# A change to a kernel

A Trainium2 kernel in raw Bass. Each change is traced through the code before it is run; then its result is given, and at the end why.

## The inputs

From the reference program:

~~~python
kernel_name = 'mk_gnn_resnorm_d1_gnn_r16_65e711'
~~~

The reference program's inputs, by name, type and shape:

~~~text
x: float32 [3125, 128]
src: int32 [100000]
dst: int32 [100000]
L0_gnn_ln1_g: float32 [2, 128]
L0_gnn_ln1_b: float32 [2, 128]
L0_gnn_Wl: float32 [2, 128, 256]
L0_gnn_bl: float32 [2, 256]
L0_gnn_Wr: float32 [2, 128, 256]
L0_gnn_br: float32 [2, 256]
L0_gnn_att: float32 [2, 2, 128]
L0_gnn_gat_b: float32 [2, 256]
L0_gnn_proj_W: float32 [2, 256, 128]
L0_gnn_proj_b: float32 [2, 128]
L0_gnn_ln2_g: float32 [2, 128]
L0_gnn_ln2_b: float32 [2, 128]
L0_gnn_W1: float32 [2, 128, 512]
L0_gnn_b1: float32 [2, 512]
L0_gnn_W2: float32 [2, 512, 128]
L0_gnn_b2: float32 [2, 128]
~~~

## The kernel

This version passes the check below. Parts that the changes do not touch are left out, as marked.

~~~python
from contextlib import ExitStack
from functools import partial
import concourse.bass as bass
from concourse import mybir
F32 = mybir.dt.float32
BF16 = mybir.dt.bfloat16
I32 = mybir.dt.int32
I16 = mybir.dt.int16
ALU = mybir.AluOpType
ACT = mybir.ActivationFunctionType
AX = mybir.AxisListType.X
P = 128
N, D, H, L, MLP, E = 3125, 128, 2, 2, 512, 100000
HD = H * D
EPS = 1e-5
SLOPE = 0.2
K = 2
UE = K * P
NU = -(-E // UE)
W = 32
HW = H * W
# ... lines 22 to 28 stand in the diff
TABW = 512
TJ = -(-E // (P * P))
EFULL = (TJ - 1) * P * P
ETILES = (E - EFULL) // P
EREST = E - EFULL - ETILES * P
NUP = TJ * P // K
RC = D + 2
XC = HD + H
MASK = 2.0 ** 100
FLOOR = -1e19
FRESH = -1e20
UT = 5
assert NT % UT == 0 and GROUPS % 2 == 1 and 2 * HALVES * RING <= TABW
def gnn(nc, x, src, dst, ln1_g, ln1_b, Wl, bl, Wr, br, att, gat_b, proj_W, proj_b, ln2_g, ln2_b, W1, b1,
        W2, b2, out):
    table = nc.dram_tensor("table", (NT * P, H * RC), F32, kind="Internal").ap()
    xr_split = nc.dram_tensor("xr_split", (3, NT * P, XC), BF16, kind="Internal").ap()
    edges_d = [nc.dram_tensor(f"edges_d{i}", (NUP, UE), I32, kind="Internal").ap() for i in range(2)]
    rel_d = nc.dram_tensor("rel_d", (TABW * UE,), I16, kind="Internal").ap()
    tabs_d = nc.dram_tensor("tabs_d", (TABW,), I32, kind="Internal").ap()
    fresh_d = nc.dram_tensor("fresh_d", (TABW,), F32, kind="Internal").ap()
    with ExitStack() as ctx:
        def sb(name, shape, dt):
            return ctx.enter_context(nc.sbuf_tensor(name, shape, dt))
        ident = sb("ident", [P, P], F32)
        ones = sb("ones", [P, P], F32)
        win_col = sb("win_col", [3 * W, 1], F32)
        src_t = sb("src_t", [P, TABW, K], I32)
        rel_s = sb("rel_s", [P, TABW // P, UE], F32)
        mask_sel = sb("mask_sel", [3 * W, HW], BF16)
        fresh = sb("fresh", [HW, TABW], F32)
        tab_b = sb("tab_b", [1, TABW], I32)
        tab_b0 = sb("tab_b0", [1, TABW], I32)
        flag_row = sb("flag_row", [1, TABW], I32)
        next_w = sb("next_w", [P, 1], F32)
        back_w = sb("back_w", [P, 1], F32)
# ... lines 65 to 71 stand in the diff
        xr3 = sb("xr3", [3 * W, NB, XC], BF16)
        psum_z = [ctx.enter_context(nc.psum_tensor(f"psum{i}", [P, 512], F32)) for i in range(8)]
        sems = []
        def end_phase():
            nc.gpsimd.dma_reset(range(sems[0].num, sems[-1].num + 1))
            nc.gpsimd.sem_clear(range(sems[0].num, sems[-1].num + 1))
            nc.all_engine_barrier()
            sems.clear()
        names = [0]
        def scratch(build, *args):
            names[0] += 1
            with ExitStack() as inner:
                def sbi(name, shape, dt):
                    return inner.enter_context(nc.sbuf_tensor(f"{name}_{names[0]}", shape, dt))
                with ExitStack() as si:
                    def semi(name):
                        sems.append(si.enter_context(nc.semaphore(f"{name}_{names[0]}")))
                        return sems[-1]
                    build(nc, sbi, semi, psum_z, *args)
                    end_phase()
        scratch(setup, dict(x=x, src=src, dst=dst, edges_d=edges_d, tabs_d=tabs_d, fresh_d=fresh_d, ident=ident,
                            ones=ones, mask_sel=mask_sel, win_col=win_col, src_t=src_t, rel_s=rel_s, fresh=fresh,
                            tab_b0=tab_b0, flag_row=flag_row, next_w=next_w, back_w=back_w, n_pass_t=n_pass_t,
                            eps_t=eps_t, xs=xs))
        n_pass = nc.values_load(n_pass_t[0:1, 0:1], min_val=1, max_val=NB)
        wlr = sb("wlr", [P, 2 * HD], F32)
        blr = sb("blr", [P, 2 * HD], F32)
        att_row = sb("att_row", [P, HD], F32)
        att08 = sb("att08", [P, HD], F32)
        gcol = sb("gcol", [P, 4], F32)
        gat_col = sb("gat_col", [P, H], F32)
        b1_col = sb("b1_col", [P, 4], F32)
        pw = sb("pw", [P, H, P], F32)
        w1 = sb("w1", [P, MLP], F32)
        w2 = sb("w2", [P, MLP // P, P], F32)
        pb_row = sb("pb_row", [P, P], F32)
        b2_row = sb("b2_row", [P, P], F32)
        wts = dict(wlr=wlr, blr=blr, att_row=att_row, gcol=gcol, gat_col=gat_col, b1_col=b1_col, pw=pw, w1=w1,
# ... lines 110 to 116 stand in the diff
        with nc.Fori(0, L) as layer:
            scratch(project_nodes, wts, st, layer)
            with nc.Fori(0, n_pass) as _:
                scratch(lay_out_steps, st)
                scratch(edge_pass, st)
            scratch(update_nodes, wts, st)
        scratch(finish, st, x, out)
def setup(nc, sb, sem, ps, g):
    lists_in = sem("lists_in")
    pads = sem("pads")
    consts = sem("consts")
    id_zero = sem("id_zero")
    rows_out = sem("rows_out")
    marks = sem("marks")
    spread = sem("spread")
    units_ready = sem("units_ready")
    steps_in = sem("steps_in")
    src_cast = sem("src_cast")
# ... lines 135 to 140 left out
    J = TABW // P
    dst_d = sb("dst_d", [P, TJ, P], I32)
    nxt_d = sb("nxt_d", [P, TJ, P], I32)
    src_d = sb("src_d", [P, TJ, P], I32)
# ... lines 145 to 147 left out
    last_i = sb("last_i", [1, NU], I32)
    last_b = sb("last_b", [1, NU], I32)
# ... lines 150 to 157 left out
    lin = sb("lin", [P, J], F32)
    stair_b = sb("stair_b", [P, 2 * J], F32)
    diff = sb("diff", [P, J], F32)
    first = sb("first", [P, J], F32)
# ... lines 162 to 165 left out
    unit_i = sb("unit_i", [P, J], I32)
    win_i = sb("win_i", [P, J], I32)
    zero_row = sb("zero_row", [1, TABW], F32)
    src_s = sb("src_s", [P, J, UE], I32)
    dst_s = sb("dst_s", [P, J, UE], I32)
    src_sf = sb("src_sf", [P, J, UE], F32)
    xs, src_t = g["xs"], g["src_t"]
    NFULL = N // P
    LISTS = 16 * 13
    with nc.Block() as block:
        @block.sync
        def _(sp):
# ... lines 178 to 191 left out
            sp.dma_start(xs[:, 0:NFULL, :], g["x"][0:NFULL * P, :].rearrange("(t p) d -> p t d", p=P)
                         ).then_inc(lists_in, 16)
            sp.dma_start(xs[0:N - NFULL * P, NFULL, :], g["x"][NFULL * P:N, :]).then_inc(lists_in, 16)
            sp.wait_ge(lists_in, LISTS)
            for r, t in enumerate((src_d, dst_d)):
                sp.dma_start(g["edges_d"][r].rearrange("u (k p) -> (u k) p", k=K).rearrange("(j c) p -> c j p", c=P),
# ... lines 198 to 205 left out
            sp.dma_start(g["fresh"][:, :], g["fresh_d"].partition_broadcast(HW)).then_inc(tabs_in, 16)
            sp.wait_ge(tabs_in, 32)
        @block.gpsimd
        def _(pool):
# ... lines 210 to 212 left out
            pool.memset(xs[:, NFULL, :], 0.0).then_inc(pads, 1)
            pool.memset(g["ident"][:, :], 0.0).then_inc(id_zero, 1)
            pool.memset(g["ones"][:, :], 1.0).then_inc(consts, 1)
            pool.memset(g["eps_t"][:, :], EPS).then_inc(consts, 1)
            pool.memset(zero_row[:, :], 0.0).then_inc(consts, 1)
            pool.wait_ge(id_zero, 1)
            pool.affine_select(out=g["ident"][:, :], in_=g["ident"][:, :], compare_op=ALU.not_equal, fill=1.0,
# ... lines 220 to 222 left out
            pool.affine_select(out=g["mask_sel"][0:W, :], in_=g["mask_sel"][0:W, :], compare_op=ALU.not_equal,
                               fill=MASK, base=0, pattern=[[0, H], [-1, W]], channel_multiplier=1
                               ).then_inc(consts, 1)
            for q in range(3):
                pool.wait_ge(consts, 5 + q)
                pool.iota(g["win_col"][W * q:W * q + W, :], [[0, 1]], base=0, channel_multiplier=1,
# ... lines 229 to 236 left out
            for r, t in enumerate((src_s, dst_s)):
                for j in range(J):
                    pool.indirect_dma_start(t[:, j, :], None, g["edges_d"][r],
                                            bass.IndirectOffsetOnAxis(ap=unit_i[:, j:j + 1], axis=0)
# ... lines 241 to 243 left out
        def _(v):
# ... lines 245 to 255 left out
            link(v.tensor_scalar(last_b[:, :], last_i[:, :], W.bit_length() - 1, None, ALU.arith_shift_right))
            link(v.tensor_copy(key[:, :], last_b[:, :]))
            link(v.tensor_tensor(key[:, :], key[:, :], unit_no[:, :], ALU.add))
            v.memset(key[0:1, NU - 1:NU], float(NU + NB - 2)).then_inc(marks, 1)
            link(v.tensor_scalar(prev_no[:, :], step_no[:, :], -1.0, None, ALU.add))
            v.wait_ge(spread, 1)
            link(v.tensor_scalar(flag[:, :], ps[1][:, 0:1], 1.0, None, ALU.min))
            link(v.tensor_scalar(keep[:, :], flag[:, :], -1.0, 1.0, ALU.mult, ALU.add))
            for j in range(2 * J):
                no = step_no if j < J else prev_no
                link(v.tensor_scalar(junk[:, j, :], ps[0][:, 0:NU], no[:, j % J:j % J + 1], 0.0, ALU.is_lt, ALU.add,
                                     accum_out=cnt[:, j:j + 1]))
            link(v.tensor_tensor(stair_b[:, 0:J], step_no[:, :], cnt[:, 0:J], ALU.subtract))
            link(v.tensor_tensor(stair_b[:, J:2 * J], prev_no[:, :], cnt[:, J:2 * J], ALU.subtract))
            link(v.tensor_scalar(stair_b[:, :], stair_b[:, :], float(NB - 1), None, ALU.min))
            link(v.tensor_scalar(lin[:, :], step_no[:, :], float(NU), flag[:, 0:1], ALU.min, ALU.mult))
            link(v.scalar_tensor_tensor(unit_f[:, :], cnt[:, 0:J], keep[:, 0:1], lin[:, :], ALU.mult, ALU.add))
            v.tensor_copy(unit_i[:, :], unit_f[:, :]).then_inc(units_ready, 1)
            link(v.tensor_scalar(win_f[:, :], stair_b[:, 0:J], keep[:, 0:1], None, ALU.mult))
            v.tensor_copy(win_i[:, :], win_f[:, :]).then_inc(tabs_ready, 1)
            link(v.tensor_tensor(diff[:, :], stair_b[:, 0:J], stair_b[:, J:2 * J], ALU.is_gt))
            link(v.tensor_scalar(first[:, :], step_no[:, :], 0.0, keep[:, 0:1], ALU.is_equal, ALU.max))
            link(v.tensor_tensor(diff[:, :], diff[:, :], first[:, :], ALU.mult))
            v.tensor_scalar(fresh_f[:, :], diff[:, :], FRESH, None, ALU.mult).then_inc(tabs_ready, 1)
            link(v.tensor_scalar(base_f[:, :], win_f[:, :], float(W), None, ALU.mult))
            link(v.tensor_scalar(g["next_w"][:, :], flag[:, :], -float(W), None, ALU.mult))
            link(v.tensor_scalar(g["back_w"][:, :], flag[:, :], float(NB * W), None, ALU.mult))
            link(v.tensor_scalar(g["flag_row"][:, :], zero_row[:, :], flag[0:1, 0:1], None, ALU.add))
            link(v.tensor_scalar(g["n_pass_t"][:, :], flag[0:1, 0:1], float(NB - 1), 1.0, ALU.mult, ALU.add))
            v.wait_ge(steps_in, 16 * 2 * J)
            v.tensor_copy(src_sf[:, :, :], src_s[:, :, :]).then_inc(src_cast, 1)
            for j in range(J):
                v.tensor_scalar(g["rel_s"][:, j, :], dst_s[:, j, :], base_f[:, j:j + 1], g["next_w"][:, 0:1],
                                ALU.subtract, ALU.subtract).then_inc(chain, 1)
            for j in range(J):
                for t in range(K):
                    c = j * K + t
                    v.wait_ge(turned, c + 1)
                    v.tensor_copy(src_t[:, P * j:P * j + P, t], ps[2 + c % 2][:, 0:P]).then_inc(copied, 1)
        @block.tensor
        def _(pe):
            pe.wait_ge(consts, 10)
            pe.wait_ge(marks, 2)
            pe.matmul(ps[0][:, 0:NU], g["ones"][0:1, :], key[:, :], start=True, stop=True)
            pe.matmul(ps[1][:, 0:1], g["ones"][:, :], uns[:, :], start=True, stop=True).then_inc(spread, 1)
            pe.wait_ge(src_cast, 2)
            for c in range(J * K):
                if c >= 2:
                    pe.wait_ge(copied, c - 1)
                pe.transpose(ps[2 + c % 2][:, 0:P], src_sf[:, c // K, c % K * P:c % K * P + P], g["ident"][:, :]
                             ).then_inc(turned, 1)
def hold(eng, semaphore, value, gate=None):
    if isinstance(value, int) and value <= 0:
        return
    eng.wait_ge(semaphore, value)
    if gate is not None:
        eng.sem_inc(gate)
def turns(eng, body):
    body(0)
    with eng.Fori(1, NT // UT) as g:
        body(g)
def row_bc(ap, n):
    return ap.unsqueeze(2).to_broadcast([ap.shape[0], ap.shape[1], n])
def center(v, link, src3, dst3, sq3, mean):
    link(v.tensor_reduce(mean[:, :], src3[:, :, :], AX, ALU.add))
    link(v.tensor_scalar(mean[:, :], mean[:, :], 1.0 / D, None, ALU.mult))
    link(v.tensor_tensor(dst3[:, :, :], src3[:, :, :], row_bc(mean[:, :], D), ALU.subtract))
def load_weights(sp, w, layer, done):
    l1 = bass.ds(layer, 1)
    loads = [
# ... lines 326 to 333 left out
        (w["pw"][:, :, :], w["proj_W"][l1].rearrange("l (h f) d -> f (l h) d", h=H)),
        (w["w2"][:, :, :], w["W2"][l1].rearrange("l (c f) d -> f (l c) d", f=P)),
        (w["gat_col"][:, :], w["gat_b"][l1].rearrange("l (h f) -> f (l h)", h=H)),
# ... lines 337 to 342 left out
def project_nodes(nc, sb, sem, ps, w, s, layer):
# ... lines 344 to 352 left out
    proj_ready = sem("proj_ready")
    proj_read = sem("proj_read")
    xr_ready = sem("xr_ready")
    hi_ready = sem("hi_ready")
    rest_ready = sem("rest_ready")
    mid_ready = sem("mid_ready")
    row_ready = sem("row_ready")
    split_ready = sem("split_ready")
    row_out = [sem(f"row_out{i}") for i in range(UT)]
    split_out = [sem(f"split_out{i}") for i in range(UT)]
    xr3_in = sem("xr3_in")
    state = sem("state")
    link_s = sem("link_s")
    var = sb("var", [P, NT], F32)
    sq = sb("sq", [P, NT, P], F32)
    xn = sb("xn", [P, UT, P], F32)
    hT = sb("hT", [P, UT, P], F32)
    row = sb("row", [P, UT, H, RC], F32)
# ... lines 371 to 377 stand in the diff
    with nc.Block() as block:
        @block.sync
        def _(sp):
            assert load_weights(sp, w, layer, weights_in) == NWTS
            @partial(turns, sp)
            def _(g):
                for k in range(UT):
                    i = g * UT + k
                    hold(sp, row_ready, i + 1, link_s)
                    sp.dma_start(s["table"][bass.ds(i * P, P), :], row[:, k, :, :].rearrange("p h c -> p (h c)")
                                 ).then_inc(row_out[k], 16)
                    hold(sp, split_ready, i + 1, link_s)
                    sp.dma_start(s["xr_split"][:, bass.ds(i * P, P), :].rearrange("q n c -> n q c"),
                                 split[:, k, :, :]).then_inc(split_out[k], 16)
            for k in range(UT):
                sp.wait_ge(row_out[k], 16 * (NT // UT))
                sp.wait_ge(split_out[k], 16 * (NT // UT))
            for q in range(3):
                sp.dma_start(s["xr3"][W * q:W * q + W, :, :],
                             s["xr_split"][q, 0:NB * W, :].rearrange("(b j) c -> j b c", j=W)).then_inc(xr3_in, 16)
# ... lines 398 to 400 left out
        def _(pool):
            pool.memset(s["acc"][:, :, :], 0.0).then_inc(state, 1)
            pool.memset(row[:, :, :, D:D + 1], 1.0).then_inc(state, 1)
            pool.tensor_copy(s["tab_b"][:, :], s["tab_b0"][:, :]).then_inc(state, 1)
        @block.vector
        def _(v):
# ... lines 407 to 411 left out
            center(v, link, xs, xc, sq, mean)
            v.tensor_copy(mean[:, 0:1], mean[:, 0:1]).then_inc(centered, 1)
            v.wait_ge(squared, 1)
            v.tensor_reduce(var[:, :], sq[:, :, :], AX, ALU.add).then_inc(var_ready, 1)
            v.wait_ge(std_ready, 1)
            link(v.reciprocal(rstd[:, :], rstd[:, :]))
            v.wait_ge(weights_in, NWTS)
            v.wait_ge(state, 3)
            link(v.tensor_scalar(s["att08"][:, :], w["att_row"][:, :], 1.0 - SLOPE, None, ALU.mult))
            base = n[0]
            @partial(turns, v)
            def _(g):
                for k in range(UT):
                    i = g * UT + k
                    v.tensor_scalar(xn[:, k, :], xc[:, bass.ds(i, 1), :].rearrange("p a d -> p (a d)"),
                                    rstd[:, bass.ds(i, 1)], None, ALU.mult).then_inc(xn_ready, 1)
                for k in range(UT):
                    i = g * UT + k
                    hold(v, proj_ready, i + 1)
                    pp = ps[bank_p[k]]
                    hold(v, row_out[k], g * 16)
                    v.tensor_tensor(row[:, k, :, 0:D], pp[:, 0:HD].rearrange("p (h d) -> p h d", h=H),
                                    w["blr"][:, 0:HD].rearrange("p (h d) -> p h d", h=H), ALU.add
                                    ).then_inc(proj_read, 1)
                    hold(v, mid_ready, g * UT)
                    v.tensor_tensor(xrf[:, k, 0:HD], pp[:, HD:2 * HD], w["blr"][:, HD:2 * HD], ALU.add
                                    ).then_inc(proj_read, 1)
                    hold(v, proj_read, 2 * i + 2)
                    for h in range(H):
                        a = w["att_row"][:, h * D:h * D + D]
                        r1 = v.tensor_tensor_reduce(sq[:, 2 * H * k + h, :], row[:, k, h, 0:D], a, SLOPE / D, 0.0, ALU.mult, ALU.add,
                                                    row[:, k, h, D + 1:D + 2])
                        r1.then_inc(row_ready, 1) if h == H - 1 else r1.then_inc(link_s, 1)
                        r2 = v.tensor_tensor_reduce(sq[:, 2 * H * k + H + h, :], xrf[:, k, h * D:h * D + D], a, SLOPE, 0.0, ALU.mult,
                                                    ALU.add, xrf[:, k, HD + h:HD + h + 1])
                        r2.then_inc(xr_ready, 1)
                for k in range(UT):
                    i = g * UT + k
                    hold(v, hi_ready, i + 1)
                    v.tensor_tensor(rest[:, k, :], xrf[:, k, :], split[:, k, 0, :], ALU.subtract
                                    ).then_inc(rest_ready, 1)
                for k in range(UT):
                    i = g * UT + k
                    hold(v, mid_ready, i + 1)
                    v.tensor_tensor(split[:, k, 2, :], rest[:, k, :], split[:, k, 1, :], ALU.subtract
                                    ).then_inc(split_ready, 1)
        @block.scalar
        def _(act):
            act.wait_ge(centered, 1)
            act.activation(sq[:, :, :], xc[:, :, :], ACT.Square).then_inc(squared, 1)
            act.wait_ge(var_ready, 1)
            act.activation(rstd[:, :], var[:, :], ACT.Sqrt, bias=s["eps_t"][:, 0:1], scale=1.0 / D
# ... lines 464 to 466 left out
            def _(g):
                for k in range(UT):
# ... lines 469 to 471 left out
                    act.activation(hT[:, k, :], ps[bank_t[k]][:, 0:P], ACT.Identity, bias=w["gcol"][:, 1:2],
                                   scale=w["gcol"][:, 0:1]).then_inc(h_ready, 1)
                for k in range(UT):
# ... lines 475 to 477 left out
                    act.copy(split[:, k, 0, :], xrf[:, k, :]).then_inc(hi_ready, 1)
                for k in range(UT):
                    i = g * UT + k
                    hold(act, rest_ready, i + 1)
                    act.copy(split[:, k, 1, :], rest[:, k, :]).then_inc(mid_ready, 1)
        @block.tensor
        def _(pe):
            pe.wait_ge(weights_in, NWTS)
            @partial(turns, pe)
            def _(g):
                for k in range(UT + 1):
                    if k < UT:
# ... lines 490 to 493 left out
                        pe.transpose(ps[bank_t[k]][:, 0:P], xn[:, k, :], s["ident"][:, :]).then_inc(xn_turned, 1)
                    if k:
# ... lines 496 to 499 left out
                        pe.matmul(ps[bank_p[j]][:, :], hT[:, j, :], w["wlr"][:, :], start=True, stop=True
                                  ).then_inc(proj_ready, 1)
def lay_out_steps(nc, sb, sem, ps, s):
# ... lines 503 to 505 left out
    with nc.Block() as block:
        @block.vector
        def _(v):
            v.tensor_scalar(s["rel_s"][:, :, :], s["rel_s"][:, :, :], s["next_w"][:, 0:1], None, ALU.add
# ... lines 510 to 517 left out
def edge_pass(nc, sb, sem, ps, s):
    rows_in = [sem(f"rows_in{i}") for i in range(RING)]
    idx_ready = sem("idx_ready")
    rel_in = [sem(f"rel_in{i}") for i in range(2)]
    one_hot_ready = sem("one_hot_ready")
    z_ready = sem("z_ready")
    prods_ready = sem("prods_ready")
    dots_done = sem("dots_done")
    score_ready = sem("score_ready")
    masked = sem("masked")
    top_ready = sem("top_ready")
    top_turned = sem("top_turned")
    unit_max = sem("unit_max")
    new_max = sem("new_max")
    drop_ready = sem("drop_ready")
    max_spread = sem("max_spread")
    shifted = sem("shifted")
    weights_ready = sem("weights_ready")
    sums_ready = sem("sums_ready")
    merged = sem("merged")
    kept = sem("kept")
    begun = sem("begun")
# ... lines 540 to 546 stand in the diff
    dots = sb("dots", [P, 2, K * H], F32)
    score = sb("score", [P, 2, K * H], F32)
    msc = sb("msc", [P, 4, K * H, W], F32)
# ... lines 550 to 591 stand in the diff
                sp.dma_start(relb[:, half, :, :].rearrange("p k e -> p (k e)"),
                             s["rel_d"][bass.ds(first, RING * UE)].partition_broadcast(3 * W)
                             ).then_inc(rel_in[half], 16)
            load(0, 0)
            load(1, RING * UE)
            with sp.Fori(1, HALVES) as h:
                for half in range(2):
                    sp.wait_ge(one_hot_ready, h * 2 * RING + (half - 1) * RING)
                    sp.sem_inc(gate)
                    load(half, (h * 2 + half) * (RING * UE))
            for half in range(2):
                sp.wait_ge(rel_in[half], 16 * HALVES)
        @block.tensor
# ... lines 605 to 642 stand in the diff
                                  stop=False)
                        pe.matmul(lin[:, t * H:t * H + H], sel, xr_b[:, HD:XC], start=False, stop=(t == K - 1))
# ... lines 645 to 666 stand in the diff
                            m = act.activation(prods[:, p, c, :], prods[:, p, c, :], ACT.Identity,
                                               bias=rows[:, kk, t, h, D + 1:D + 2], accum_out=dots[:, p, c:c + 1])
                    m.then_inc(dots_done, 1)
# ... lines 670 to 766 stand in the diff
    chain = sem("chain")
    att_ready = sem("att_ready")
    att_turned = sem("att_turned")
    gt_ready = sem("gt_ready")
    proj_ready = sem("proj_ready")
    x_ready = sem("x_ready")
    centered = sem("centered")
    squared = sem("squared")
    var_ready = sem("var_ready")
    std_ready = sem("std_ready")
    xn_ready = sem("xn_ready")
    xn_turned = sem("xn_turned")
    h_ready = sem("h_ready")
    up_ready = sem("up_ready")
    gelu_ready = sem("gelu_ready")
    down_ready = sem("down_ready")
    y_ready = sem("y_ready")
    link_s = sem("link_s")
    rel_back = sem("rel_back")
    q = P // W
    gT = sb("gT", [P, UT, H, P], F32)
    rden = sb("rden", [HW, NBP], F32)
    sq = sb("sq", [P, NT, P], F32)
    var = sb("var", [P, NT], F32)
    xn = sb("xn", [P, UT, P], F32)
    hT = sb("hT", [P, UT, P], F32)
# ... lines 793 to 799 stand in the diff
    def tile(ap, i):
        return ap[:, bass.ds(i, 1), :].rearrange("p a d -> p (a d)")
    with nc.Block() as block:
        @block.vector
        def _(v):
            n = [0]
            def link(ins):
                n[0] += 1
                ins.then_inc(chain, 1)
                v.wait_ge(chain, n[0])
            v.tensor_scalar(s["rel_s"][:, :, :], s["rel_s"][:, :, :], s["back_w"][:, 0:1], None, ALU.add
                            ).then_inc(rel_back, 1)
            link(v.tensor_scalar(rden[:, :], acc[:, :, D], 1e-16, None, ALU.add))
            link(v.reciprocal(rden[:, :], rden[:, :]))
            @partial(turns, v)
            def _(g):
                for k in range(UT):
                    i = g * UT + k
                    v.tensor_tensor(an[:, k, :, :], acc[:, bass.ds(i * q, q), 0:D],
                                    row_bc(rden[:, bass.ds(i * q, q)], D), ALU.mult).then_inc(att_ready, 1)
                for k in range(UT):
                    i = g * UT + k
                    hold(v, proj_ready, i + 1)
                    v.tensor_tensor(tmp[:, k, :], ps[bank2[k]][:, 0:P], w["pb_row"][:, :], ALU.add
                                    ).then_inc(y_ready, 1)
                    hold(v, y_ready, i + 1)
                    v.tensor_tensor(tile(xs, i), tile(xs, i), tmp[:, k, :], ALU.add).then_inc(x_ready, 1)
            v.wait_ge(x_ready, NT)
            center(v, link, xs, xc, sq, mean)
            v.tensor_copy(mean[:, 0:1], mean[:, 0:1]).then_inc(centered, 1)
            v.wait_ge(squared, 1)
            v.tensor_reduce(var[:, :], sq[:, :, :], AX, ALU.add).then_inc(var_ready, 1)
            v.wait_ge(std_ready, 1)
            link(v.reciprocal(rstd[:, :], rstd[:, :]))
            @partial(turns, v)
            def _(g):
                for k in range(UT):
                    i = g * UT + k
                    v.tensor_scalar(xn[:, k, :], tile(xc, i), rstd[:, bass.ds(i, 1)], None, ALU.mult
                                    ).then_inc(xn_ready, 1)
                for k in range(UT):
                    i = g * UT + k
                    hold(v, down_ready, i + 1)
                    v.tensor_tensor(tmp[:, k, :], ps[bank3[k]][:, 0:P], w["b2_row"][:, :], ALU.add
                                    ).then_inc(y_ready, 1)
                    hold(v, y_ready, NT + i + 1)
                    v.tensor_tensor(tile(xs, i), tile(xs, i), tmp[:, k, :], ALU.add).then_inc(x_ready, 1)
        @block.scalar
        def _(act):
            @partial(turns, act)
            def _(g):
                for k in range(UT):
# ... lines 852 to 855 left out
                    t4 = ps[bank[k]][:, 0:q * HW].rearrange("p (q h w) -> p q h w", q=q, h=H)
                    for h in range(H):
# ... lines 858 to 860 left out
            act.activation(sq[:, :, :], xc[:, :, :], ACT.Square).then_inc(squared, 1)
            act.wait_ge(var_ready, 1)
            act.activation(rstd[:, :], var[:, :], ACT.Sqrt, bias=s["eps_t"][:, 0:1], scale=1.0 / D
                           ).then_inc(std_ready, 1)
            @partial(turns, act)
            def _(g):
                for k in range(UT):
                    i = g * UT + k
                    hold(act, xn_turned, i + 1)
                    act.activation(hT[:, k, :], ps[bank[k]][:, 0:P], ACT.Identity, bias=w["gcol"][:, 3:4],
                                   scale=w["gcol"][:, 2:3]).then_inc(h_ready, 1)
                for k in range(UT):
# ... lines 873 to 876 left out
                    for c in range(MLP // P):
                        m = act.activation(ge[:, k, c, :], ps[bank2[k]][:, c * P:c * P + P], ACT.Gelu_apprx_tanh,
# ... lines 879 to 881 left out
        def _(pe):
            @partial(turns, pe)
            def _(g):
                for k in range(UT):
# ... lines 886 to 888 left out
                    for j in range(q):
                        m = pe.transpose(ps[bank[k]][:, j * HW:j * HW + HW], an[:, k, j, :],
                                         s["ident"][0:HW, 0:HW])
                    m.then_inc(att_turned, 1)
                for k in range(UT):
# ... lines 894 to 896 left out
                    for h in range(H):
                        m = pe.matmul(ps[bank2[k]][:, 0:P], gT[:, k, h, :], w["pw"][:, h, :], start=(h == 0),
                                      stop=(h == H - 1))
                    m.then_inc(proj_ready, 1)
            pe.wait_ge(x_ready, NT)
            @partial(turns, pe)
            def _(g):
                for k in range(UT):
# ... lines 905 to 907 left out
                    pe.transpose(ps[bank[k]][:, 0:P], xn[:, k, :], s["ident"][:, :]).then_inc(xn_turned, 1)
                for k in range(UT + 1):
                    if k < UT:
# ... lines 911 to 913 left out
                        for c in range(MLP // P):
                            m = pe.matmul(ps[bank2[k]][:, c * P:c * P + P], w["w1"][:, c * P:c * P + P],
                                          hT[:, k, :], start=True, stop=True)
                        m.then_inc(up_ready, 1)
                    if k:
                        j = k - 1
                        i = g * UT + j
                        hold(pe, gelu_ready, i + 1)
                        hold(pe, y_ready, NT + g * UT + max(j - 1, 0))
                        for c in range(MLP // P):
                            m = pe.matmul(ps[bank3[j]][:, 0:P], ge[:, j, c, :], w["w2"][:, c, :], start=(c == 0),
                                          stop=(c == MLP // P - 1))
                        m.then_inc(down_ready, 1)
def finish(nc, sb, sem, ps, s, x, out):
    chain = sem("chain")
    x_in = sem("x_in")
    centered = sem("centered")
    squared = sem("squared")
    var_ready = sem("var_ready")
    std_ready = sem("std_ready")
    y_ready = sem("y_ready")
    stored = sem("stored")
# ... lines 936 to 942 stand in the diff
        def _(sp):
            sp.dma_start(x0[:, 0:F, :], x[0:F * P, :].rearrange("(t p) d -> p t d", p=P)).then_inc(x_in, 16)
            sp.dma_start(x0[0:N - F * P, F, :], x[F * P:N, :]).then_inc(x_in, 16)
            sp.wait_ge(y_ready, 1)
            sp.dma_start(out[0:F * P, :].rearrange("(t p) d -> p t d", p=P), sq[:, 0:F, :]).then_inc(stored, 16)
            sp.dma_start(out[F * P:N, :], sq[0:N - F * P, F, :]).then_inc(stored, 16)
            sp.wait_ge(stored, 32)
        @block.vector
        def _(v):
            n = [0]
            def link(ins):
                n[0] += 1
                ins.then_inc(chain, 1)
                v.wait_ge(chain, n[0])
            v.wait_ge(x_in, 32)
            link(v.tensor_tensor(xs[:, 0:F, :], xs[:, 0:F, :], x0[:, 0:F, :], ALU.add))
            link(v.tensor_tensor(xs[0:N - F * P, F, :], xs[0:N - F * P, F, :], x0[0:N - F * P, F, :], ALU.add))
            center(v, link, xs, xc, sq, mean)
            v.tensor_copy(mean[:, 0:1], mean[:, 0:1]).then_inc(centered, 1)
            v.wait_ge(squared, 1)
            v.tensor_reduce(var[:, :], sq[:, :, :], AX, ALU.add).then_inc(var_ready, 1)
            v.wait_ge(std_ready, 1)
            link(v.reciprocal(rstd[:, :], rstd[:, :]))
            v.tensor_tensor(sq[:, :, :], xc[:, :, :], row_bc(rstd[:, :], D), ALU.mult).then_inc(y_ready, 1)
        @block.scalar
        def _(act):
            act.wait_ge(centered, 1)
            act.activation(sq[:, :, :], xc[:, :, :], ACT.Square).then_inc(squared, 1)
            act.wait_ge(var_ready, 1)
            act.activation(rstd[:, :], var[:, :], ACT.Sqrt, bias=s["eps_t"][:, 0:1], scale=1.0 / D
# ... lines 973 to 976 left out
_OUTS = [((N, D), 'float32')]
# ... lines 978 to 995 left out
~~~

## The check

Each version is built for the chip and then run in the instruction-level simulator with its race detector on. The run must end, and the outputs must be finite and agree with the reference within bounds. A version can fail by a data race, a semaphore race, a deadlock, NaN or inf, wrong values, a read of memory that it has not written, or a refusal by the build. The simulator fills memory that was never written with NaN and refuses most reads of bytes that still belong to an earlier tile.

## Change 1, to the kernel above

~~~diff
--- before.py
+++ after.py
@@ -22,7 +22,7 @@
 NB = -(-N // W)
 NT = -(-N // P)
 NBP = NT * P // W
-RING = 8
+RING = 12
 GROUPS = -(-(NU + NB - 1) // RING)
 NS = GROUPS * RING
 HALVES = GROUPS // 2 + 1
@@ -65,7 +65,6 @@
         n_pass_t = sb("n_pass_t", [1, 1], I32)
         eps_t = sb("eps_t", [P, 1], F32)
         xs = sb("xs", [P, NT, P], F32)
-        xc = sb("xc", [P, NT, P], F32)
         mean = sb("mean", [P, NT], F32)
         rstd = sb("rstd", [P, NT], F32)
         acc = sb("acc", [HW, NBP, D + 1], F32)
@@ -110,7 +109,7 @@
                    w2=w2, pb_row=pb_row, b2_row=b2_row, Wl=Wl, Wr=Wr, bl=bl, br=br, att=att, gat_b=gat_b,
                    proj_W=proj_W, proj_b=proj_b, ln1_g=ln1_g, ln1_b=ln1_b, ln2_g=ln2_g, ln2_b=ln2_b, W1=W1, b1=b1,
                    W2=W2, b2=b2)
-        st = dict(ident=ident, ones=ones, xs=xs, xc=xc, mean=mean, rstd=rstd, eps_t=eps_t, table=table,
+        st = dict(ident=ident, ones=ones, xs=xs, mean=mean, rstd=rstd, eps_t=eps_t, table=table,
                   xr_split=xr_split, xr3=xr3, acc=acc, mask_sel=mask_sel, win_col=win_col, src_t=src_t,
                   rel_s=rel_s, rel_d=rel_d, fresh=fresh, att08=att08, tab_b=tab_b,
                   tab_b0=tab_b0, flag_row=flag_row, next_w=next_w, back_w=back_w)
@@ -371,7 +370,8 @@
     xrf = sb("xrf", [P, UT, XC], F32)
     rest = sb("rest", [P, UT, XC], F32)
     split = sb("split", [P, UT, 3, XC], BF16)
-    xs, xc, mean, rstd = s["xs"], s["xc"], s["mean"], s["rstd"]
+    xc = sb("xc", [P, NT, P], F32)
+    xs, mean, rstd = s["xs"], s["mean"], s["rstd"]
     NWTS = 16 * 16
     bank_t = [0, 1, 2, 0, 1]
     bank_p = [3, 4, 5, 3, 4]
@@ -540,7 +540,7 @@
     gate = sem("gate")
     tab_next = sem("tab_next")
     rows = sb("rows", [P, RING, K, H, RC], F32)
-    idx = sb("idx", [P, RING, K], I32)
+    idx = sb("idx", [P, 2, RING, K], I32)
     relb = sb("relb", [3 * W, 2, RING, UE], I16)
     oh = sb("oh", [3 * W, 2, UE], BF16)
     prods = sb("prods", [P, 2, K * H, D], F32)
@@ -550,42 +550,58 @@
     top = sb("top", [P, 2, HW], F32)
     umax = sb("umax", [HW, 1], F32)
     nmax = sb("nmax", [HW, 2, 1], F32)
-    drop = sb("drop", [HW, 2, 1], F32)
+    drop = sb("drop", [HW, 4, 1], F32)
     dmax = sb("dmax", [P, 2, K * HW], F32)
     wgt = sb("wgt", [P, 2, K, HW], F32)
     decay = sb("decay", [HW, 4, 1], F32)
     carry = sb("carry", [HW, 2, D + 1], F32)
-    BZ, BR, BT, BM, BS = (0, 1), (2, 3), 4, 7, (5, 6)
+    BZ, BR, BT, BS = (0, 1), (2, 3, 4), 5, (6, 7)
+    TM = P
     MS = 8
     acc = s["acc"]
     def exists(i, lag):
         return not isinstance(i, int) or 0 <= i - lag < NS
     def groups(eng, tick, lo, tail):
         for k in range(RING):
-            tick(k, lambda c, k=k: k + c)
+            tick(k, lambda c, k=k: k + c, 0)
         with eng.Fori(1, GROUPS) as g:
             r = {c: eng.snap(g * RING + c) for c in range(lo, RING + 2)}
             for k in range(RING):
-                tick(k, lambda c, k=k: r[k + c])
+                tick(k, lambda c, k=k: r[k + c], g)
         for k in range(tail):
-            tick(k, lambda c, k=k: NS + k + c)
+            tick(k, lambda c, k=k: NS + k + c, GROUPS)
+    def pairs(eng, tick, lo, tail):
+        for k in range(RING):
+            tick(k, lambda c, k=k: k + c, 0, 0)
+        with eng.Fori(1, HALVES) as h:
+            for half in (1, 0):
+                r = {c: eng.snap(h * (2 * RING) - half * RING + c) for c in range(lo, RING + 2)}
+                for k in range(RING):
+                    tick(k, lambda c, k=k: r[k + c], half, h)
+        for k in range(tail):
+            tick(k, lambda c, k=k: NS + k + c, 0, HALVES)
     with nc.Block() as block:
         @block.gpsimd
         def _(pool):
-            def tick(k, at):
+            def take(half, first):
+                pool.tensor_copy(idx[:, half, :, :], s["src_t"][:, bass.ds(first, RING), :]).then_inc(idx_ready, 1)
+            def tick(k, at, half, turn):
                 i = at(0)
                 hold(pool, sums_ready, at(1 - RING), gate)
-                pool.tensor_copy(idx[:, k, :], s["src_t"][:, bass.ds(i, 1), :].rearrange("p a k -> p (a k)")
-                                 ).then_inc(idx_ready, 1)
-                hold(pool, idx_ready, at(1), gate)
+                if k == 0:
+                    hold(pool, idx_ready, turn * 2 - half + 1, gate)
                 for t in range(K):
                     pool.indirect_dma_start(rows[:, k, t, :, :].rearrange("p h c -> p (h c)"), None,
                                             s["table"][:, :],
-                                            bass.IndirectOffsetOnAxis(ap=idx[:, k, t:t + 1], axis=0)
+                                            bass.IndirectOffsetOnAxis(ap=idx[:, half, k, t:t + 1], axis=0)
                                             ).then_inc(rows_in[k], 16)
-            groups(pool, tick, 1 - RING, 0)
+                if k == RING - 1:
+                    take(1 - half, at(1))
+            take(0, 0)
+            pairs(pool, tick, 1 - RING, 0)
             for k in range(RING):
                 pool.wait_ge(rows_in[k], 16 * K * GROUPS)
+            pool.wait_ge(idx_ready, GROUPS + 1)
         @block.sync
         def _(sp):
             def load(half, first):
@@ -605,38 +621,27 @@
         def _(pe):
             def tick(k, at, turn):
                 i = at(0)
-                if exists(i, 3):
-                    hold(pe, top_ready, at(-2), gate)
-                    hold(pe, unit_max, at(-3), gate)
-                    pe.transpose(ps[BT][0:HW, 0:P], top[:, (k - 3) % 2, :], s["ident"][:, :]).then_inc(top_turned, 1)
                 if exists(i, 0):
                     b = pe.value_load(s["tab_b"][0:1, bass.ds(i, 1)], min_val=0, max_val=NB - 1)
-                    z, lin = ps[BZ[k % 2]], ps[BR[k % 2]]
-                    hold(pe, prods_ready, at(-1), gate)
+                    hold(pe, one_hot_ready, at(1), gate)
+                elif exists(i, 3):
+                    hold(pe, top_ready, at(-2), gate)
+                elif exists(i, 4):
+                    hold(pe, new_max, at(-3), gate)
+                if exists(i, 3):
+                    pe.transpose(ps[BT][0:HW, 0:P], top[:, (k - 3) % 2, :], s["ident"][:, :]
+                                 ).then_inc(top_turned, 1)
+                if exists(i, 4):
+                    pe.transpose(ps[BT][:, TM:TM + HW], nmax[:, k % 2, :].to_broadcast([HW, P]),
+                                 s["ident"][0:HW, 0:HW]).then_inc(max_spread, 1)
+                if exists(i, 0):
+                    z, lin = ps[BZ[k % 2]], ps[BR[k % 3]]
                     pe.wait_ge(rows_in[k], turn * (16 * K) + 16 * K)
                     pe.sem_inc(gate)
                     for t in range(K):
                         pe.matmul(z[:, t * HD:t * HD + HD], s["ident"][:, :], rows[:, k, t, :, 0:D],
                                   start=(t == 0), stop=False)
-                if exists(i, 5):
-                    hold(pe, weights_ready, at(-4))
-                    hold(pe, merged, at(-6))
-                    kk = (k - 5) % RING
-                    out = ps[BS[kk % 2]]
-                    for t in range(K):
-                        for h in range(H):
-                            m = pe.matmul(out[h * W:h * W + W, 0:D + 1], wgt[:, kk % 2, t, h * W:h * W + W],
-                                          rows[:, kk, t, h, 0:D + 1], start=(t == 0), stop=(t == K - 1))
-                    m.then_inc(sums_ready, 1)
-                if exists(i, 3):
-                    hold(pe, new_max, at(-2), gate)
-                    hold(pe, shifted, at(-3), gate)
-                    pe.transpose(ps[BM][:, 0:HW], nmax[:, (k - 3) % 2, :].to_broadcast([HW, P]),
-                                 s["ident"][0:HW, 0:HW]).then_inc(max_spread, 1)
-                if exists(i, 0):
                     xr_b = s["xr3"][:, bass.ds(b, 1), :].rearrange("p a c -> p (a c)")
-                    hold(pe, masked, at(-1), gate)
-                    hold(pe, one_hot_ready, at(1), gate)
                     for t in range(K):
                         sel = oh[:, k % 2, t * P:t * P + P]
                         pe.matmul(lin[:, MS + t * HW:MS + t * HW + HW], sel, s["mask_sel"][:, :], start=(t == 0),
@@ -645,22 +650,31 @@
                         m = pe.matmul(z[:, t * HD:t * HD + HD], sel, xr_b[:, 0:HD], start=False,
                                       stop=(t == K - 1))
                     m.then_inc(z_ready, 1)
-            for k in range(RING):
-                tick(k, lambda c, k=k: k + c, 0)
-            with pe.Fori(1, GROUPS) as g:
-                r = {c: pe.snap(g * RING + c) for c in range(-6, RING + 1)}
-                for k in range(RING):
-                    tick(k, lambda c, k=k: r[k + c], g)
-            for k in range(5):
-                tick(k, lambda c, k=k: NS + k + c, 0)
+                if exists(i, 5):
+                    hold(pe, weights_ready, at(-4))
+                    if not exists(i, 0):
+                        hold(pe, merged, at(-6))
+                    kk = (k - 5) % RING
+                    out = ps[BS[kk % 2]]
+                    for t in range(K):
+                        for h in range(H):
+                            m = pe.matmul(out[h * W:h * W + W, 0:D + 1], wgt[:, kk % 2, t, h * W:h * W + W],
+                                          rows[:, kk, t, h, 0:D + 1], start=(t == 0), stop=(t == K - 1))
+                    m.then_inc(sums_ready, 1)
+            groups(pe, tick, -6, 5)
         @block.scalar
         def _(act):
-            def tick(k, at):
+            def tick(k, at, turn):
                 i = at(0)
+                if exists(i, 7):
+                    b = act.value_load(s["tab_b"][0:1, bass.ds(at(-7), 1)], min_val=0, max_val=NB - 1)
+                    hold(act, merged, at(-6))
+                    hold(act, kept, at(-7))
+                    act.copy(acc[:, bass.ds(b, 1), :].rearrange("p a c -> p (a c)"), carry[:, (k - 7) % 2, :]
+                             ).then_inc(kept, 1)
                 if exists(i, 1):
                     p, kk = (k - 1) % 2, (k - 1) % RING
                     hold(act, prods_ready, at(0))
-                    hold(act, score_ready, at(-2))
                     for t in range(K):
                         for h in range(H):
                             c = t * H + h
@@ -670,97 +684,80 @@
                 if exists(i, 4):
                     p = k % 2
                     hold(act, shifted, at(-3))
-                    hold(act, sums_ready, at(-5))
-                    act.activation(decay[:, k % 4, :], drop[:, p, :], ACT.Exp)
+                    act.activation(decay[:, k % 4, :], drop[:, k % 4, :], ACT.Exp)
                     act.activation(wgt[:, p, :, :].rearrange("p t c -> p (t c)"), dmax[:, p, :], ACT.Exp
                                    ).then_inc(weights_ready, 1)
-                if exists(i, 7):
-                    b = act.value_load(s["tab_b"][0:1, bass.ds(at(-7), 1)], min_val=0, max_val=NB - 1)
-                    hold(act, merged, at(-6))
-                    hold(act, kept, at(-7))
-                    act.copy(acc[:, bass.ds(b, 1), :].rearrange("p a c -> p (a c)"), carry[:, (k - 7) % 2, :]
-                             ).then_inc(kept, 1)
             groups(act, tick, -7, 7)
         @block.vector
         def _(v):
             def one_hot(k, at, c, half):
                 kk = (k + c) % RING
-                hold(v, z_ready, at(c - 1))
                 v.tensor_scalar(oh[:, kk % 2, :], relb[:, half if k + c < RING else 1 - half, kk, :],
                                 s["win_col"][:, 0:1], None, ALU.is_equal).then_inc(one_hot_ready, 1)
-            def tick(k, at, half, next_in):
+            def tick(k, at, half, turn):
                 i = at(0)
                 p = k % 2
                 if exists(i, 1):
                     q = (k - 1) % 2
                     hold(v, z_ready, at(0))
-                    hold(v, dots_done, at(-2))
                     v.scalar_tensor_tensor(prods[:, q, :, :].rearrange("p (t h) d -> p t (h d)", t=K),
                                            ps[BZ[q]][:, :].rearrange("p (t c) -> p t c", t=K), 0.0,
                                            s["att08"][:, :].unsqueeze(1).to_broadcast([P, K, HD]),
                                            ALU.max, ALU.mult).then_inc(prods_ready, 1)
                 if exists(i, 3):
-                    hold(v, top_turned, at(-2))
+                    hold(v, max_spread if exists(i, 4) else top_turned, at(-3) if exists(i, 4) else at(-2))
                     v.tensor_reduce(umax[:, :], ps[BT][0:HW, 0:P], AX, ALU.max).then_inc(unit_max, 1)
+                if exists(i, 2):
+                    hold(v, dots_done, at(-1))
+                    v.tensor_tensor(score[:, p, :], dots[:, p, :], ps[BR[(k - 2) % 3]][:, 0:K * H], ALU.add
+                                    ).then_inc(score_ready, 1)
                 if exists(i, 4):
-                    hold(v, max_spread, at(-3))
-                    hold(v, weights_ready, at(-5))
+                    if not exists(i, 3):
+                        hold(v, max_spread, at(-3))
+                    if not exists(i, 2):
+                        hold(v, weights_ready, at(-5))
                     v.tensor_tensor(dmax[:, p, :].rearrange("p (t c) -> p t c", t=K),
                                     msc[:, k % 4, :, :].rearrange("p (t h) w -> p t (h w)", t=K),
-                                    ps[BM][:, 0:HW].unsqueeze(1).to_broadcast([P, K, HW]), ALU.subtract
+                                    ps[BT][:, TM:TM + HW].unsqueeze(1).to_broadcast([P, K, HW]), ALU.subtract
                                     ).then_inc(shifted, 1)
-                if exists(i, 2):
-                    hold(v, dots_done, at(-1))
-                    v.tensor_tensor(score[:, p, :], dots[:, p, :], ps[BR[p]][:, 0:K * H], ALU.add
-                                    ).then_inc(score_ready, 1)
                 if exists(i, 3):
                     q = (k - 3) % 2
                     fresh = s["fresh"][:, bass.ds(at(-3), 1)]
                     hold(v, unit_max, at(-2))
-                    hold(v, max_spread, at(-4))
                     v.scalar_tensor_tensor(nmax[:, q, :], nmax[:, 1 - q, :], fresh, umax[:, :], ALU.add, ALU.max
                                            ).then_inc(new_max, 1)
                 if exists(i, 2):
                     hold(v, score_ready, at(-1))
                     v.scalar_tensor_tensor(msc[:, (k - 2) % 4, :, :],
-                                           ps[BR[p]][:, MS:MS + K * HW].rearrange("p (c w) -> p c w", w=W), -MASK,
-                                           score[:, p, :].unsqueeze(2).to_broadcast([P, K * H, W]),
+                                           ps[BR[(k - 2) % 3]][:, MS:MS + K * HW].rearrange("p (c w) -> p c w", w=W),
+                                           -MASK, score[:, p, :].unsqueeze(2).to_broadcast([P, K * H, W]),
                                            ALU.add, ALU.add).then_inc(masked, 1)
                 if exists(i, 3):
                     hold(v, new_max, at(-2))
-                    hold(v, weights_ready, at(-4))
-                    v.scalar_tensor_tensor(drop[:, q, :], nmax[:, 1 - q, :], fresh, nmax[:, q, :], ALU.add,
-                                           ALU.subtract).then_inc(drop_ready, 1)
+                    v.scalar_tensor_tensor(drop[:, (k - 3) % 4, :], nmax[:, 1 - q, :], fresh, nmax[:, q, :],
+                                           ALU.add, ALU.subtract).then_inc(drop_ready, 1)
+                if exists(i, 6):
+                    hold(v, sums_ready, at(-5))
+                    hold(v, merged, at(-6))
+                    if not exists(i, 2):
+                        hold(v, kept, at(-7))
+                    v.scalar_tensor_tensor(carry[:, p, :], carry[:, 1 - p, :], decay[:, (k - 6) % 4, :],
+                                           ps[BS[p]][0:HW, 0:D + 1], ALU.mult, ALU.add).then_inc(merged, 1)
                 if exists(i, 2):
                     hold(v, masked, at(-1))
-                    hold(v, top_turned, at(-3))
                     m4 = msc[:, (k - 2) % 4, :, :].rearrange("p (t h) w -> p t (h w)", t=K)
                     v.scalar_tensor_tensor(top[:, p, :], m4[:, 0, :], FLOOR, m4[:, 1, :], ALU.max, ALU.max
                                            ).then_inc(top_ready, 1)
                 if k == RING - 1 and exists(i, -1):
-                    v.wait_ge(rel_in[1 - half], next_in)
+                    v.wait_ge(rel_in[1 - half], turn * 16 + 16)
                 if exists(i, -1):
                     one_hot(k, at, 1, half)
-                if exists(i, 6):
-                    hold(v, sums_ready, at(-5))
-                    hold(v, merged, at(-6))
-                    hold(v, kept, at(-7))
-                    v.scalar_tensor_tensor(carry[:, p, :], carry[:, 1 - p, :], decay[:, (k - 6) % 4, :],
-                                           ps[BS[p]][0:HW, 0:D + 1], ALU.mult, ALU.add).then_inc(merged, 1)
             v.memset(nmax[:, 1, :], 0.0).then_inc(begun, 1)
             v.memset(carry[:, 1, :], 0.0).then_inc(begun, 1)
             v.wait_ge(begun, 2)
             v.wait_ge(rel_in[0], 16)
             one_hot(0, lambda c: c, 0, 0)
-            for k in range(RING):
-                tick(k, lambda c, k=k: k + c, 0, 16)
-            with v.Fori(1, (GROUPS + 1) // 2) as h:
-                for q in range(2):
-                    r = {c: v.snap(h * (2 * RING) + (q - 1) * RING + c) for c in range(-7, RING + 2)}
-                    for k in range(RING):
-                        tick(k, lambda c, k=k: r[k + c], 1 - q, h * 16 + 16)
-            for k in range(6):
-                tick(k, lambda c, k=k: NS + k + c, 0, 0)
+            pairs(v, tick, -7, 6)
             v.wait_ge(kept, NS)
             v.tensor_tensor(s["tab_b"][:, :], s["tab_b"][:, :], s["flag_row"][:, :], ALU.add).then_inc(tab_next, 1)
 def update_nodes(nc, sb, sem, ps, w, s):
@@ -793,7 +790,8 @@
     ge = sb("ge", [P, UT, MLP // P, P], F32)
     an = ge[0:HW, :, 0:q, :]
     tmp = sb("tmp", [P, UT, P], F32)
-    xs, xc, mean, rstd, acc = s["xs"], s["xc"], s["mean"], s["rstd"], s["acc"]
+    xc = sb("xc", [P, NT, P], F32)
+    xs, mean, rstd, acc = s["xs"], s["mean"], s["rstd"], s["acc"]
     bank = [0, 1, 2, 0, 1]
     bank2 = [3, 4, 5, 3, 4]
     bank3 = [6, 7, 6, 7, 6]
@@ -936,7 +934,8 @@
     x0 = sb("x0", [P, NT, P], F32)
     sq = sb("sq", [P, NT, P], F32)
     var = sb("var", [P, NT], F32)
-    xs, xc, mean, rstd = s["xs"], s["xc"], s["mean"], s["rstd"]
+    xc = sb("xc", [P, NT, P], F32)
+    xs, mean, rstd = s["xs"], s["mean"], s["rstd"]
     F = N // P
     with nc.Block() as block:
         @block.sync
~~~

### Trace

1. Hunks in order.
   - `RING` 8→12.
   - Persistent `xc` is dropped and becomes a phase-local buffer in `project_nodes`, `update_nodes` and `finish`.
   - `idx` gets two halves and `drop` gets four slots.
   - Banks: `BZ` 0,1; `BR` 2,3,4; `BT` 5, which also takes the spread at columns 128..191; `BS` 6,7. `BM` is gone.
   - `groups` passes a turn, and `pairs` is new.
   - Pool copies indices once per 12 steps.
   - PE is reordered, with most waits replaced by `one_hot_ready`.
   - ACT moves the `acc` copy first and loses the `score_ready` and `sums_ready` waits.
   - Vector is reordered and loses many waits.

2. Constants. NU=391 and NB=98, so GROUPS=ceil(488/12)=41, which is odd. NS=492, HALVES=21, and 2·21·12=504 ≤ 512, so the assert holds. 12 divides by 2, 3 and 4, so `k%2`, `k%3` and `k%4` continue across groups. Old NS was exactly 488, so steps 488..491 are new. Is their content harmless? The last key is 487, so at step 488 `cnt`=391, giving unit 391, and `edges_d` has NUP=448 rows. `stair_b` is min(97,97)=97, equal to step 487's, so `diff`=0 and no fresh start occurs; 489..491 clamp to 97. With `flag` set, `lin` already uses min(step, NU)=391, so that unit was already visited. The pad fill itself is left out. `src_t`, `fresh` and `rel_s` cover 512.

3. Space. In bytes per partition, `rows` goes 16640→24960 (+8320), `relb` 8192→12288 (+4096), `idx` 64→192 (+128) and `drop` +8: 12552 in total. Removed `xc` is 25·128·4=12800. The edge phase therefore shrinks by 248, and the three phases with a local `xc` keep their total. `center` writes all of `xc` before `Square` or the normalisation reads it, in each phase; no value crosses phases. Closed. Four more semaphores come from `rows_in`, for a few tens in the phase.

4. Pool. `take(0, 0)` makes `idx_ready` 1, and tick 0 waits for 1. Tick 11 takes half 1 from step 12 (count 2), and h=1 half=1 waits 2−1+1=2. Tick 23 takes half 0 (count 3), and half=0 waits 3. The last tick is 12+20·24−1=491; it reads `src_t` 492..503, inside 512. Count 42 equals `GROUPS + 1`. May tick 23 overwrite `idx` half 0 while a gather still reads it? It first waits `sums_ready` ≥ 12, so unit 11's sums are done, and PE waited `rows_in` before them. Closed. `rows[k]` reuse rests on the same wait.

5. `relb`. Half 0 of turn h reloads after `one_hot_ready` ≥ 24h−12, and its old units end at 24h−13. Half 1 waits for 24h. Vector at h=20, half 0, k=11 waits `rel_in[1]` ≥ 336=16·21. Every load was issued. Closed.

6. Vector tick i, called V(i), in order: prods(i−1), umax(i−3), score(i−2), dmax(i−4), nmax(i−3), msc(i−2), drop(i−3), carry(i−6), top(i−2), one_hot(i+1). PE tick P(i): wait one_hot(i), transpose top(i−3), spread nmax(i−4), z(i) and lin(i), sums(i−5). The Trainium skill states that Vector and Scalar queues are strict FIFO, that engine-attached increments fire at completion, and that matmuls complete in program order. Passing code also lets `row_ready` on the last head cover the earlier head's write.

7. Does P(i) hold everything it needs through `hold(pe, one_hot_ready, at(1), gate)`? That is V(i−1)'s last instruction, so these precede it: top(i−3), nmax(i−4) in slot `k % 2`, the read of `BZ[k%2]` by prods(i−2), the reads of `BR[k%3]` by score and msc of i−3, both reads of `BT` (umax(i−4), dmax(i−5)), and the read of `BS` by carry(i−7). Each dropped PE wait is covered. At P(5), sums(0) goes to bank 6; P(7) reuses it after V(6) read it.

8. Do PE and Vector meet in bank 5? V(i) reads `BT` only after `max_spread` ≥ i−3, the second transpose of P(i). P(i+1) writes again only after V(i) ends. At i=3 no spread exists and `top_turned` ≥ 1 is used. In bank 4 and its peers, V(i) reads `(i-2)%3` while P(i) writes `i%3`. P(i+1) writes the slot being read, but only after V(i) ends. The two transposes share a bank but neither accumulates, and `first_mm` clears only bits, not data. Columns 0..127 and 128..191 are disjoint.

9. Vector's dropped waits.
   - prods(i−1) over i−3: V(i−1) waited `dots_done` ≥ i−2.
   - `oh` slot for i+1: its reader z(i−1) is covered by `z_ready` ≥ i at the top of V(i).
   - top over i−4 and nmax over i−5: both were read in P(i−1), before the spread that V(i) awaited.
   - dmax over i−6: P(i−1) waited `weights_ready` ≥ i−5 before its sums, and the spread of P(i) follows.
   - drop slot for i−3 over i−7: V(i−1) waited `sums_ready` ≥ i−6, which follows that unit's weights.
   - carry over i−8: A(i−1) (ACT tick i−1) now does the `acc` copy before its dots, and V(i) waited `dots_done` ≥ i−1 first. The moved block is what makes this hold.

   nmax(i−4) as an input was awaited through `new_max` in V(i−1).

10. ACT. dots(i−1) over i−3: `prods_ready` ≥ i follows V(i−1)'s score. wgt(i−4) over i−6, without its `sums_ready` wait: `shifted` ≥ i−3 follows `max_spread` of P(i), which follows sums(i−6) in P(i−1). decay slot `k%4` was last read by carry(i−8) in V(i−2). drop(i−4) was written in V(i−1) at (k−4)%4, the slot read. Closed.

11. Tail. P(492..494) wait `top_ready` ≥ i−2; top(i−3) is issued in V(i−1) after the `BT` reads and nmax. P(495) waits `new_max` ≥ 492, set in V(494) after both `BT` reads. V(495) skips umax and takes its own `max_spread` ≥ 492. V(494) and V(495) wait `weights_ready` explicitly, and V(494) to V(497) wait `kept`. PE from 492 waits `merged` ≥ i−6. PE ends at 496, Vector at 497 and ACT at 498, where `kept` reaches 492, the value awaited before `tab_b` changes.

12. Is there a wait cycle? V(i) needs P(i)'s transposes, which need V(i−1) and P(i−1)'s sums, which need A(i−2), which needs V(i−2)'s dmax. V(i) needs A(i−1)'s dots, which need V(i−2)'s carry. Carry(i−6) needs sums in P(i−1). Gathers for unit i need sums(i−12) from P(i−7). All point backward.

13. Snapped values. Pool makes 25 per half, Vector 21 against 17. Highest keys used are `r[12]` and lowest `r[-11]`, both in range. Whether register space suffices is not settled by the Trainium skill, and remains a small build risk.

14. Weighing: no fault was found. The riskiest accesses are ACT's overwrite of `wgt` without `sums_ready`, closed by `hold(v, max_spread if exists(i, 4) else top_turned, ...)` ahead of `shifted`, and the `carry` overwrite, closed by `hold(v, dots_done, at(-1))` with the copy moved first. The forecast is a pass, with residual doubt over registers and the new padding steps.

Verdict before the run: it passes the check (chance of passing: 85 in 100).

### Result

The version passed the check.

## Why change 1 passed

A near version failed with a data race:

~~~text
PsumBankConflict: PSUM bank conflict (core 0): DVE READ(psum5) and the earlier PE WRITE(psum5) both use PSUM bank 5, partitions 0-31, and nothing orders them: the earlier instruction is PE instruction #95 and engine DVE is only synchronized with PE instructions through #94.
Prior Instruction I-1567 :  PE Matmult out=[dt.float32@psum5_set+128:[[512, 128], [1, 64]]] in=[dt.float32@ident_set:[[128, 64], [1, 64]], dt.float32@nmax_4_set:[[2, 64], [0, 128]]] start_tensor_calc=True stop_tensor_calc=True is_transpose=True tile_size=(64, 128) tile_position=(0, 0)  update:S[max_spread_4]++1
[cut]
~~~

From that version to this one:

~~~diff
--- before.py
+++ after.py
@@ -625,6 +625,8 @@
                     b = pe.value_load(s["tab_b"][0:1, bass.ds(i, 1)], min_val=0, max_val=NB - 1)
                     hold(pe, one_hot_ready, at(1), gate)
-                else:
-                    hold(pe, top_ready if exists(i, 3) else new_max, at(-2) if exists(i, 3) else at(-3), gate)
+                elif exists(i, 3):
+                    hold(pe, top_ready, at(-2), gate)
+                elif exists(i, 4):
+                    hold(pe, new_max, at(-3), gate)
                 if exists(i, 3):
                     pe.transpose(ps[BT][0:HW, 0:P], top[:, (k - 3) % 2, :], s["ident"][:, :]
@@ -704,5 +706,5 @@
                                            ALU.max, ALU.mult).then_inc(prods_ready, 1)
                 if exists(i, 3):
-                    hold(v, top_turned, at(-2))
+                    hold(v, max_spread if exists(i, 4) else top_turned, at(-3) if exists(i, 4) else at(-2))
                     v.tensor_reduce(umax[:, :], ps[BT][0:HW, 0:P], AX, ALU.max).then_inc(unit_max, 1)
                 if exists(i, 2):
@@ -711,5 +713,6 @@
                                     ).then_inc(score_ready, 1)
                 if exists(i, 4):
-                    hold(v, max_spread, at(-3))
+                    if not exists(i, 3):
+                        hold(v, max_spread, at(-3))
                     if not exists(i, 2):
                         hold(v, weights_ready, at(-5))
~~~

The place most likely to break is bank 5, which now holds both PE transposes: the `top` transpose in columns 0 to 127 and the `nmax` spread in columns 128 to 191 (`TM = P`). In PE tick i the spread directly follows the `top` transpose.

The near version let Vector reduce after `hold(v, top_turned, at(-2))`, which covers only the first transpose. Its message fits: Vector is synchronized through PE #94, while #95, the transpose of `nmax_4` to `psum5_set+128` that increments `max_spread`, is unordered with a Vector read of bank 5. The message does not name the reader, but the near version's `dmax` read already stood behind `hold(v, max_spread, at(-3))`, which leaves the `umax` `tensor_reduce`.

This version waits for `max_spread` at i−3 before that reduce. PE tick i raises `max_spread` to exactly i−3, so both writes have ended. Only i=3, which has no spread, uses `top_turned`, and V(495), which has no reduce, takes its own `max_spread` wait. In the other direction, PE tick i+1 waits for `one_hot(i+1)`, the last Vector instruction of tick i, as long as unit i+1 exists; P(492) to P(495) wait for `top_ready` or `new_max`, which Vector raises after its reads of the bank.

The first hunk of the diff mends a separate fault that the message does not report. In the near version P(496) waited for `new_max` ≥ 493, but only 492 increments are made, so the run would have hung there. With `elif exists(i, 4)` that tick takes no such wait.

The rule comes from the message and the Trainium skill's PSUM page: two engines in one bank and quadrant must be ordered even on disjoint columns. Before the change the spread had its own bank, `BM` = 7.

The trace in hindsight. The forecast was right. Step 8 decided it: apart from i=3, which has no spread, it tied every Vector read of bank 5 to `max_spread` ≥ i−3, the second transpose of P(i), and set the next write after V(i). Steps 7 and 9 to 11 close the removed waits, and their counts recompute. Step 2's harmlessness of steps 488 to 491 leaned on a pad fill that is left out, and step 13 left register space open; the pass settles both for this build and simulator. Completion order on the chip's Vector engine was not run.

To carry over. When two PE results are moved into one PSUM bank and quadrant, and PE issues the second write without waiting for the reader of the first, make every reader on another engine wait for the last PE write of that tick into the bank, even if it reads only the first result's columns.
